# A change to a kernel

A Trainium2 kernel in raw Bass. Each change is traced through the code before it is run; then its result is given, and at the end why.

## The inputs

From the reference program:

~~~python
kernel_name = 'mk_conv_preact_d4_conv_nchw8_r4_adc212'
~~~

The reference program's inputs, by name, type and shape:

~~~text
x: float32 [2, 8, 256, 256]
L0_conv_w1: float32 [8, 256, 1024]
L0_conv_b1: float32 [8, 1024]
L0_conv_w2: float32 [8, 1024, 256]
L0_conv_b2: float32 [8, 256]
L1_conv_weight: float32 [8, 8, 3, 3]
L1_conv_bias: float32 [8]
L2_conv_w1: float32 [8, 256, 1024]
L2_conv_b1: float32 [8, 1024]
L2_conv_w2: float32 [8, 1024, 256]
L2_conv_b2: float32 [8, 256]
L3_conv_w1: float32 [8, 256, 1024]
L3_conv_b1: float32 [8, 1024]
L3_conv_w2: float32 [8, 1024, 256]
L3_conv_b2: float32 [8, 256]
~~~

## The kernel

This version passes the check below. Parts that the changes do not touch are left out, as marked.

~~~python
from contextlib import ExitStack
import concourse.bass as bass
import concourse.mybir as mybir
F32 = mybir.dt.float32
F32R = mybir.dt.float32r
ALU = mybir.AluOpType
ACT = mybir.ActivationFunctionType
AX = mybir.AxisListType
B, C, N, D, H = 2, 8, 256, 256, 1024
PART = 128
DC = D // PART
NC = N // PART
TOK = B * N
HT = H // PART
NPAIR = C // 2
LAYERS = 3
EXPERTS = LAYERS * C
BCOLS = C * HT + C * DC
GN_EPS = 1e-5
RING = 4
GROUPS = 2
SPAN = PART // GROUPS
SQUARE = 32
NSQ = PART // SQUARE
# ... lines 25 to 34 left out
BOTH = tuple(range(B))
HALVED = (C - 1, C)
PASSES = [(E, bs) for E in range(EXPERTS) for bs in (((0,), (1,)) if E in HALVED else (BOTH,))]
UNITS = HT * len(PASSES)
FINAL = len(PASSES) - 1
# ... lines 40 to 45 left out
def unit(p, t):
    return HT * p + t
def halved(p):
    return len(PASSES[p][1]) == 1
def width(p):
    return N * len(PASSES[p][1])
SPLITS = [(p, b) for p, (E, bs) in enumerate(PASSES) for b in bs]
def split_no(p, b):
    return SPLITS.index((p, b))
def evicted_by(p):
    return DC * (p + 1)
PA, PB, PC, PD = (pass_of(E, b) for E in HALVED for b in range(B))
def split_steps():
    at = {}
    for p, b in SPLITS[2:]:
# ... lines 61 to 67 stand in the diff
    return (0, 1, 4, 2, 3, 5, 6, 7)[k] if E == 0 else k
def split_by(E, k):
    return 8 * E + [chunk(E, i) for i in range(8)].index(k) + 1
def weight_steps():
    at = {0: [(0, 2)], 1: [(0, 3), (0, 4)], 2: [(0, 5), (0, 6)], 3: [(0, 7)]}
    for E in range(1, EXPERTS):
        p = first_pass(E) - 1
        steps = [unit(p, t) for t in range(HT)]
        if E == 1:
            steps = [3, 4, 4, 5, 5, 6, 7, 7]
        elif E == C:
            steps = [unit(q, t) for q in (PA, PB) for t in (1, 3, 5, 7)]
        elif E == C + 1:
            steps = [unit(PC, 7)] + [unit(PD, t) for t in range(1, 8)]
        for k, u in enumerate(steps):
            at.setdefault(u, []).append((E, k))
# ... lines 84 to 98 stand in the diff
    ((6,), (0,), 0, dict(early=unit(PA, 6), sums={6: unit(PB, 2)}, aggregate=unit(PB, 2), mean=unit(PB, 3),
                         variance=unit(PB, 4), eps=unit(PB, 4), scale=unit(PB, 5))),
    ((6,), (1,), 0, dict(early=unit(PB, 6))),
    ((0,), (0,), 0.5, {}),
    ((0,), (1,), 0.5, dict(sums={0: unit(PC, 2)}, aggregate=unit(PC, 2), mean=unit(PC, 4), variance=unit(PC, 5),
                           eps=unit(PC, 5), scale=unit(PC, 5))),
    ((2,), BOTH, 0.5, usual(PD, {2: unit(PD, 0)})),
    ((4, 6), BOTH, 0.5, usual(pass_of(10, 0), {6: unit(pass_of(9, 0), 4), 4: unit(pass_of(10, 0), 0)})),
    ((0, 2, 4), BOTH, 1, dict(sums={0: unit(pass_of(11, 0), 0), 2: unit(pass_of(13, 0), 0),
                                    4: unit(pass_of(14, 0), 3)},
                              aggregate=unit(pass_of(14, 0), 4), mean=unit(pass_of(14, 0), 5),
                              variance=unit(pass_of(14, 0), 6), eps=unit(pass_of(14, 0), 7),
# ... lines 111 to 116 stand in the diff
LAST_JOB = LAST_CONV_JOB[B - 1]
FIRST_JOB = LAST_JOB + 1
def jobs_at(stage, u):
    return [J for J, job in enumerate(JOBS) if job[3].get(stage) == u]
def made_by(E):
    return (-1, 0.5, 1)[E // C]
def place(of):
    return (-1, 0, 0.5, 1).index(of)
def job_of(E, b):
    e = E % C
    return next(J for J, job in enumerate(JOBS) if job[2] == made_by(E) and e - e % 2 in job[0] and b in job[1])
def weighed(J):
    return sum(len(job[0]) * len(job[1]) for job in JOBS[:J])
# ... lines 130 to 145 left out
def build(nc, x, w1, b1, w2, b2, cw, cb, out):
    x1_dram = nc.dram_tensor("x1_scratch", (C, DP, TOK), F32, kind="Internal").ap()
    with ExitStack() as ctx:
# ... lines 149 to 152 left out
        def sem(name):
            return ctx.enter_context(nc.semaphore(name))
# ... lines 155 to 157 left out
        XT = sb("XT", [PART, DC, C, B, N])
        W1raw = sb("W1raw", [PART, DC, H])
        W2raw = sb("W2raw", [PART, HT, D])
        W1h = sb("W1h", [PART, 2, DC, H], F32R)
        W1l = sb("W1l", [PART, 2, DC, H], F32R)
        W2h = sb("W2h", [PART, 2, HT, D], F32R)
        W2l = sb("W2l", [PART, 2, HT, D], F32R)
        XN = sb("XN", [PART, DC, B, N])
        Xh = sb("Xh", [PART, 2, DC, B, N], F32R)
        Xl = sb("Xl", [PART, 2, DC, B, N], F32R)
        ident = sb("ident", [PART, PART])
# ... lines 169 to 172 left out
        bias2_rows = sb("bias2_rows", [LAYERS * C * DC, PART])
        bias2_apart = sb("bias2_apart", [LAYERS * C * DC, PART])
        BT1 = sb("BT1", [PART, LAYERS, C * HT])
        BT2 = sb("BT2", [PART, LAYERS, C, DC])
        BN = sb("BN", [PART, NPAIR, B, 2, 6])
# ... lines 178 to 182 left out
        NEG = sb("NEG", [PART, LAYERS + 1, NPAIR, 2, B])
        RS = sb("RS", [PART, LAYERS + 1, NPAIR, B])
# ... lines 185 to 212 left out
        with ExitStack() as use:
            NAT = sb("NAT", [PART, NPAIR, B, 2, NC, D], F32, use)
        with ExitStack() as use:
            XFIN = sb("XFIN", [PART, 2, DC, B, N], F32, use)
            OUTT = sb("OUTT", [PART, B, NC * D], F32, use)
        XC = sb("XC", [PART, B, NBLK, NP])
        HR = sb("HR", [PART, 2, TOK])
        Hh = sb("Hh", [PART, RING, TOK], F32R)
        Hl = sb("Hl", [PART, RING, TOK], F32R)
        G1 = [bank(f"G1_{i}") for i in range(2)]
        ACC = [[bank(f"ACC_{i}_{m}") for m in range(DC)] for i in range(2)]
        STAT = bank("STAT")
# ... lines 225 to 231 stand in the diff
        consts, diag_zero = sem("consts"), sem("diag_zero")
        in_turned = sem("in_turned")
        in_tr, in_evac_act, in_evac_dve = sem("in_tr"), sem("in_evac_act"), sem("in_evac_dve")
        bias_moved, bias_tr, bias1_t, bias2_t = sem("bias_moved"), sem("bias_tr"), sem("bias1_t"), sem("bias2_t")
        bn_done, mv_done, mean_mm, dm_done = sem("bn_done"), sem("mv_done"), sem("mean_mm"), sem("dm_done")
        sq_done = sem("sq_done")
        q_done, var_mm, ve_done, rs_done, neg_done = (sem("q_done"), sem("var_mm"), sem("ve_done"), sem("rs_done"),
                                                     sem("neg_done"))
        whi, wlo = sem("whi"), sem("wlo")
        xn_done, xhi, xlo = sem("xn_done"), sem("xhi"), sem("xlo")
        g1_done, gelu_done, hhi, hlo, g2_done = (sem("g1_done"), sem("gelu_done"), sem("hhi"), sem("hlo"),
                                                 sem("g2_done"))
        evicted = sem("evicted")
        prep = sem("prep")
        x1_out, xc_in = sem("x1_out"), sem("xc_in")
        x1_last = [sem(f"x1_last{b}") for b in range(B)]
        xc_last = [sem(f"xc_last{b}") for b in range(B)]
        cst_done, pads = sem("cst_done"), sem("pads")
        chi, clo, conv_mm, cadded = sem("chi"), sem("clo"), sem("conv_mm"), sem("cadded")
        mean_fixed, signs_done, cb_done = sem("mean_fixed"), sem("signs_done"), sem("cb_done")
        cb_made, bt2b_done, signs_mm = sem("cb_made"), sem("bt2b_done"), sem("signs_mm")
        x2_in = [sem(f"x2_in{b}") for b in range(B)]
        out_evac = sem("out_evac")
        final_in, final_done, final_dve = sem("final_in"), sem("final_done"), sem("final_dve")
        out_st = [sem(f"out_st{b}") for b in range(B)]
# ... lines 257 to 265 left out
        def kept(J, t):
            es, bs, of, _ = JOBS[J]
            return t[:, place(of), es[0] // 2:es[0] // 2 + len(es)]
        def acc(p, m):
            return ACC[p % 2][m][:, 0:width(p)]
        def conv_bank(q):
            return (ACC[PC % 2] + [TR])[q % BANKS]
        def w1_loaded(E):
            return 16 * min(E, C - 1) + 16 * GROUPS * max(E + 1 - C, 0)
        def w2_columns(w, E):
            return w.rearrange("p t (c g i) -> p (t c) g i", c=DC, g=GROUPS)
        def w2_stored(w, E):
            if E < C or E == EXPERTS - 1:
# ... lines 279 to 285 stand in the diff
            return 16 * NSQ * e
        def same_slot(p):
            E, bs = PASSES[p]
# ... lines 289 to 298 stand in the diff
                        own = x[b, 2 * g + e, 0, SQUARE * k:SQUARE * (k + 1)]
# ... lines 300 to 306 stand in the diff
                    sp.dma_start(bias2_rows[C * DC * f:C * DC * (f + 1)], b2[f].rearrange("e (c p) -> (e c) p", p=PART)
                                 ).then_inc(bias_in, 16)
            def load_w1(E):
                f, e = divmod(E, C)
                wait(sp, wlo, split_by(E - 1, 3) if E else 0)
                if f == 0:
                    sp.dma_start(W1raw[:], w1[f][e].rearrange("(c p) h -> p c h", p=PART)).then_inc(w1_in, 16)
                    return
                for g in range(GROUPS):
                    sp.dma_start(W1raw[g:PART:GROUPS], w1[f][e].rearrange("(c g i) h -> g i c h", g=GROUPS, i=SPAN)[g]
                                 ).then_inc(w1_in, 16)
            def load_w2(E):
                f, e = divmod(E, C)
                wait(sp, wlo, 8 * E)
                sp.dma_start(W2raw[:], w2[f][e].rearrange("(t p) d -> p t d", p=PART)).then_inc(w2_in, 16)
            for e in range(2):
                sp.dma_start(NAT[:, 0, 0, e], x[0, e].rearrange("(c p) d -> p c d", p=PART)).then_inc(x_first[B * e], 16)
            for hh in range(2):
                sp.dma_start(W1raw[:, :, 512 * hh:512 * hh + 512],
                             w1[0][0][:, 512 * hh:512 * hh + 512].rearrange("(c p) h -> p c h", p=PART)
                             ).then_inc(w1_first[hh], 16)
                if hh == 0:
# ... lines 329 to 338 stand in the diff
            load_w1(2)
            load_squares(2, 1)
            load_w2(2)
            def load_conv():
                for i in range(C):
                    sp.dma_start(conv_rep[i:PART:C], cw[:, i].rearrange("o a b -> o (a b)").unsqueeze(0)
                                 .broadcast_to([ROWS, C, KS * KS])).then_inc(conv_in, 16)
                sp.dma_start(conv_out[:], cw.rearrange("o i a b -> o (i a b)").unsqueeze(0)
                             .broadcast_to([ROWS, C, C * KS * KS])).then_inc(conv_in, 16)
                sp.dma_start(conv_bias[:], cb.unsqueeze(0).broadcast_to([PART, C])).then_inc(conv_in, 16)
            def store_x1(e, bs, done):
                sp.wait_ge(evicted, evicted_by(pass_of(e, bs[-1])))
                cols = slice(bs[0] * N, (bs[-1] + 1) * N)
                rows = x1_dram[e, :, cols].rearrange("r (b n) -> r b n", n=N)
                for i, b in enumerate(bs):
                    sp.dma_start(rows[1:D + 1, i].rearrange("(c p) n -> p c n", p=PART), XT[:, :, e, b]
# ... lines 355 to 357 left out
                sp.dma_start(rows[0:1], XT[0:1, 0, e, bs[0]:bs[-1] + 1]).then_inc(done, 16)
            def load_xc(e, bs, stored, value, done):
                if e == 0:
                    sp.wait_ge(in_turned, B * C // 2)
                sp.wait_ge(stored, value)
                for b in bs:
# ... lines 364 to 366 left out
                    sp.dma_start(XC[e:PART:C, b, :, 1:N + 1], windows).then_inc(done, 16)
            def give_back(q):
                b, own = blocks(q)
                sp.wait_ge(cadded, q + 1)
# ... lines 371 to 399 left out
            def store_out(e, b, n):
                if e == C - 1 and b == B - 1:
                    sp.wait_ge(final_dve, 1)
                else:
                    sp.wait_ge(out_evac, 2 * n - 1 + b)
# ... lines 405 to 409 left out
                for k in range(NSQ):
                    own = out[b, e, 0, run * k:run * (k + 1)]
                    runs = bass.AP(tensor=own.tensor, offset=own.offset,
# ... lines 413 to 425 left out
            for b in range(B):
                sp.wait_ge(out_st[b], stored(C - 1) + 16)
        @block.gpsimd
        def _(pool):
            nc.gpsimd.memset(ident[:], 0.0).then_inc(diag_zero, 1)
# ... lines 431 to 445 left out
            def rstd(J):
                es, bs, of, _ = JOBS[J]
                pool.wait_ge(ve_done, J + 1)
                nc.gpsimd.tensor_tensor(kept(J, RS)[:, :, bs[0]:bs[-1] + 1], of_job(J, VE), of_job(J, half), ALU.pow
                                        ).then_inc(rs_done, 1)
# ... lines 451 to 456 left out
            for J in range(NJOBS):
                rstd(J)
                if J == 0:
                    pool.wait_ge(bias_in, 16 * 2 * LAYERS)
                    nc.gpsimd.tensor_copy(bias2_apart[:].rearrange("r (i g) -> r g i", g=GROUPS),
                                          bias2_rows[:].rearrange("r (g i) -> r g i", g=GROUPS)).then_inc(bias_moved, 1)
                for b in range(B):
                    if J == LAST_CONV_JOB[b]:
                        double_edges(b)
        @block.scalar
        def _(act):
# ... lines 468 to 475 stand in the diff
            def w_hi(E, k):
                par, free = E % 2, HT * (last_pass(E - 2) + 1) if E >= 2 else 0
                k = chunk(E, k)
                if k < 4:
                    hh, c = divmod(k, DC)
# ... lines 481 to 484 left out
                    wait(act, g1_done, free)
                    at = slice(hh * 512, hh * 512 + 512)
                    dst, src = W1h[:, par, c, at], W1raw[:, c, at]
                else:
# ... lines 489 to 493 left out
                    at = slice(2 * (k - 4), 2 * (k - 4) + 2)
                    dst, src = w2_stored(W2h[:, par, at], E), w2_columns(W2raw[:, at], E)
                nc.scalar.activation(dst, src, ACT.Copy).then_inc(whi, 1)
            def x_hi(p, b):
                E = PASSES[p][0]
                par = E % 2
                act.wait_ge(xn_done, split_no(p, b) + 1)
                if E >= 2:
                    act.wait_ge(g1_done, HT * (pass_of(E - 2, b) + 1))
                nc.scalar.activation(Xh[:, par, :, b], XN[:, :, b], ACT.Copy).then_inc(xhi, 1)
            def gelu(u):
# ... lines 505 to 507 left out
                act.wait_ge(g1_done, u + 1)
# ... lines 509 to 511 left out
                nc.scalar.activation(HR[:, u % 2, 0:n], G1[u % 2][:, 0:n], act_of_layer,
                                     bias=BT1[:, f, col:col + 1]).then_inc(gelu_done, 1)
                act.wait_ge(gelu_done, u + 1)
# ... lines 515 to 528 left out
            def give_back(q):
# ... lines 530 to 533 left out
                for j, n, c, g, i in rows_back(own.stop - 1):
                    nc.scalar.dma_start(XT[GROUPS * i + g:GROUPS * (i + n):GROUPS, c, :, b],
                                        XC[j * C:(j + n) * C, b, own.stop - 1, 1:N + 1]).then_inc(x2_in[b], 16)
            for e in range(2):
                nc.scalar.dma_start(NAT[:, 0, 1, e], x[1, e].rearrange("(c p) d -> p c d", p=PART)
                                    ).then_inc(x_first[B * e + 1], 16)
            act.wait_ge(consts, 2)
            nc.scalar.activation(gelu_table[:], half[:, 0], ACT.Gelu_apprx_tanh)
            for i in range(4):
# ... lines 543 to 555 stand in the diff
                E = PASSES[p][0]
                if u == unit(PC, 0):
                    for q in range(B * TILES):
                        conv_high(q)
                        if q >= BEHIND:
                            give_back(q - BEHIND)
                        if q == FIRST["round"]:
                            x_hi(PC, 0)
                    for q in range(B * TILES - BEHIND, B * TILES):
                        give_back(q)
                gelu(u)
                for weight in WEIGHTS_AT.get(u, ()):
# ... lines 568 to 573 stand in the diff
                                 ).then_inc(out_evac, 1)
        @block.vector
        def _(dve):
            def x_evac(i):
                e, b = divmod(i, B)
                dve.wait_ge(in_tr, i + 1)
                nc.vector.tensor_copy(XT[:, :, e, b], bank_of(i)[:].rearrange("p (c n) -> p c n", c=DC)
                                      ).then_inc(in_evac_dve, 1)
# ... lines 582 to 598 stand in the diff
                        elif of == 0.5:
                            dve.wait_ge(x2_in[b], 16 * PIECES_BACK)
                        elif of == 1:
                            dve.wait_ge(evicted, evicted_by(pass_of(C + e + i, b)))
                        nc.vector.bn_stats(BN[:, e // 2, b, i], XT[:, :, e + i, b]).then_inc(bn_done, 1)
                        summed[0] += 1
                if of == 0.5:
                    dve.wait_ge(bn_done, summed[0])
                    for b in bs:
                        dve.wait_ge(cb_done, b + 1)
                        for i in channels:
                            at = BN[:, e // 2, b, i, 1:5:3]
                            nc.vector.tensor_scalar(at, at, CB[:, e + i, b:b + 1], None, ALU.add).then_inc(mean_fixed, 1)
                            fixed[0] += 1
            def aggregate(J):
                es, bs, of, _ = JOBS[J]
                dve.wait_ge(bn_done, summed[0])
                wait(dve, mean_fixed, fixed[0])
                for k, e in enumerate(es):
                    for b in bs:
                        nc.vector.bn_aggr(MV[:, k, b], BN[:, e // 2, b].rearrange("p i s -> p (i s)")).then_inc(mv_done, 1)
            def deviate(J):
                es, bs, of, _ = JOBS[J]
# ... lines 622 to 625 left out
                if of != 0.5:
                    nc.vector.tensor_scalar(neg[:, :, 0], stat(J, 0), -1.0, None, ALU.mult).then_inc(neg_done, 1)
                else:
                    bias = CB[:, es[0]:es[-1] + 2, bs[0]:bs[-1] + 1].rearrange("p (k i) b -> p k i b", i=2)
                    nc.vector.tensor_tensor(neg, bias, stat(J, 0).unsqueeze(2).broadcast_to([PART, len(es), 2, len(bs)]),
                                            ALU.subtract).then_inc(neg_done, 1)
                dve.wait_ge(dm_done, J + 1)
                nc.vector.tensor_tensor(of_job(J, SQ), of_job(J, DM), of_job(J, DM), ALU.mult).then_inc(sq_done, 1)
                dve.wait_ge(sq_done, J + 1)
                nc.vector.tensor_tensor(of_job(J, Q), of_job(J, SQ), mv[:, :, :, 1], ALU.add).then_inc(q_done, 1)
            def add_eps(J):
                dve.wait_ge(var_mm, J + 1)
                wait(dve, rs_done, J)
                nc.vector.tensor_scalar(of_job(J, VE), stat(J, 1), GN_EPS, None, ALU.add).then_inc(ve_done, 1)
            def w_lo(E, k):
                par = E % 2
                dve.wait_ge(whi, 8 * E + k + 1)
                k = chunk(E, k)
                if k < 4:
                    hh, c = divmod(k, DC)
                    at = slice(hh * 512, hh * 512 + 512)
                    dst, src, high = W1l[:, par, c, at], W1raw[:, c, at], W1h[:, par, c, at]
                else:
                    at = slice(2 * (k - 4), 2 * (k - 4) + 2)
                    dst, high = w2_stored(W2l[:, par, at], E), w2_stored(W2h[:, par, at], E)
                    src = w2_columns(W2raw[:, at], E)
                nc.vector.tensor_tensor(dst, src, high.bitcast(F32), ALU.subtract).then_inc(wlo, 1)
            def norm(p, b):
                E = PASSES[p][0]
                J = job_of(E, b)
                l, g = place(made_by(E)), E % C // 2
                i = E % 2 if made_by(E) == 0.5 else 0
                dve.wait_ge(neg_done, J + 1)
# ... lines 659 to 667 stand in the diff
                n = width(u // HT)
                dve.wait_ge(hhi, u + 1)
                nc.vector.tensor_tensor(Hl[:, u % RING, 0:n], HR[:, u % 2, 0:n],
                                        Hh[:, u % RING, 0:n].bitcast(F32), ALU.subtract).then_inc(hlo, 1)
            def evict(p, bs=None):
                E, bs = PASSES[p][0], bs or PASSES[p][1]
                f, e = divmod(E, C)
                dve.wait_ge(g2_done, HT * (p + 1))
# ... lines 676 to 678 left out
                for m in range(DC):
                    for part in parts:
                        own = slice(part[0], part[-1] + 1)
                        first = part[0] - PASSES[p][1][0]
                        cols = slice(first * N, (first + len(part)) * N)
                        at = XT[:, m, e, own]
                        dst = XFIN[:, E % 2, m, own] if f == LAYERS - 1 else at
                        bias = BT2B[:, part[0], e, m:m + 1] if f == 1 else BT2[:, f, e, m:m + 1]
                        ins = nc.vector.scalar_tensor_tensor(dst, acc(p, m)[:, cols].rearrange("p (b n) -> p b n", n=N),
                                                             bias, at, ALU.add, ALU.add)
                    ins.then_inc(evicted, 1)
            def turn_out(E, b):
                n = E - 2 * C
                dve.wait_ge(evicted, evicted_by(len(PASSES) - EXPERTS + E))
                wait(dve, out_st[b], stored(n))
                for c in range(DC):
                    dst = OUTT[:, b].rearrange("p (s c g o) -> p c s o g", c=DC, g=GROUPS, o=SQUARE // GROUPS)[:, c]
                    ins = nc.vector.transpose(dst, XFIN[:, E % 2, c, b].rearrange("p (i s) -> p s i", i=SQUARE))
                ins.then_inc(out_evac, 1)
            def add_final_bias():
                e = C - 1
                for m in range(DC):
                    at = XT[:, m, e]
                    nc.vector.tensor_scalar(at, at, BT2[:, LAYERS - 1, e, m:m + 1], None, ALU.add).then_inc(final_in, 1)
            def to_partitions(b):
                dve.wait_ge(neg_done, LAST_CONV_JOB[b] + 1)
                dve.wait_ge(rs_done, LAST_CONV_JOB[b] + 1)
                nc.vector.tensor_tensor(of_group[:], RS[:, place(0), :, b], group[:], ALU.mult).then_inc(cst_done, 1)
                dve.wait_ge(cst_done, 2 * b + 1)
                nc.vector.tensor_reduce(CST[:, b:b + 1], of_group[:], AX.X, ALU.add).then_inc(cst_done, 1)
            def biases_of(b):
# ... lines 710 to 714 left out
                nc.vector.tensor_tensor(shifted[:], signs[:], shift[:].unsqueeze(1).broadcast_to([PART, C, NPAIR]),
                                        ALU.mult).then_inc(cb_made, 1)
                dve.wait_ge(cb_made, 3 * b + 2)
                nc.vector.tensor_reduce(CB[:, :, b], shifted[:], AX.X, ALU.add).then_inc(cb_made, 1)
                dve.wait_ge(cb_made, 3 * b + 3)
                nc.vector.tensor_tensor(CB[:, :, b], CB[:, :, b], conv_bias[:], ALU.add).then_inc(cb_done, 1)
                dve.wait_ge(cb_done, b + 1)
                nc.vector.tensor_tensor(BT2B[:, b], BT2[:, 1], CB[:, :, b].unsqueeze(2).broadcast_to([PART, C, DC]),
                                        ALU.add).then_inc(bt2b_done, 1)
# ... lines 724 to 739 left out
            def signs_of_pairs():
# ... lines 741 to 749 left out
                nc.vector.tensor_reduce(own_sum[:], own_sign[:], AX.X, ALU.add).then_inc(signs_done, 1)
                dve.wait_ge(signs_done, 4)
                nc.vector.scalar_tensor_tensor(own_apart[:], channel[:].unsqueeze(2).broadcast_to([PART, C, NPAIR]),
                                               conv_mean[:, 0:1],
                                               own_sum[:].unsqueeze(1).broadcast_to([PART, C, NPAIR]),
                                               ALU.mult, ALU.mult).then_inc(signs_done, 1)
            def signs_everywhere():
                dve.wait_ge(signs_mm, 1)
                nc.vector.tensor_scalar(signs[:], STAT[:, 64:64 + C * NPAIR].rearrange("p (o g) -> p o g", o=C),
                                        float(C), None, ALU.mult).then_inc(signs_done, 1)
            def band(kh):
# ... lines 761 to 769 left out
                nc.vector.tensor_tensor(band_sum[:], band_tap[:, 0], band_tap[:, 1], ALU.add).then_inc(prep, 1)
                dve.wait_ge(prep, before + KS + 1)
                nc.vector.tensor_tensor(BAND[:, kh], band_sum[:], band_tap[:, 2], ALU.add).then_inc(prep, 1)
# ... lines 773 to 780 left out
            def conv_add(q):
# ... lines 782 to 784 left out
                at = XC[:, b, own, 1:N + 1]
                nc.vector.scalar_tensor_tensor(at, conv_bank(q)[:, 0:w * N].rearrange("p (k n) -> p k n", k=w),
                                               conv_mean[:, 0:1], at, ALU.mult, ALU.add).then_inc(cadded, 1)
            def beside_tile(q):
# ... lines 789 to 794 left out
                if q == LAST["mean"]:
                    deviate(LAST_JOB)
                if q == LAST["eps"]:
                    add_eps(LAST_JOB)
                if q == LAST["scale"]:
                    to_partitions(B - 1)
                if q == FIRST["sums"]:
                    sums(FIRST_JOB, 0)
                if q == FIRST["aggregate"]:
                    aggregate(FIRST_JOB)
                if q == FIRST["mean"]:
                    deviate(FIRST_JOB)
                if q == FIRST["eps"]:
                    add_eps(FIRST_JOB)
                if q == FIRST["scale"]:
# ... lines 810 to 843 stand in the diff
                    for q in range(B * TILES):
                        if q + 1 < B * TILES:
                            conv_low(q + 1)
                        conv_add(q)
                        beside_tile(q)
                if t == 2 and p > 0 and p != PC:
                    evict(p - 1)
                for J in jobs_at("aggregate", u):
                    if "early" in JOBS[J][3]:
                        sums(J, JOBS[J][0][0], (1,))
                        aggregate(J)
                h_lo(u)
                for weight in WEIGHTS_AT.get(u, ()):
                    w_lo(*weight)
# ... lines 858 to 866 stand in the diff
                            if steps.get("sums", {}).get(e) == u:
                                sums(J, e)
                                if steps["aggregate"] == u:
                                    aggregate(J)
                    if steps.get("mean") == u:
                        deviate(J)
                    if steps.get("eps") == u:
                        add_eps(J)
                    if steps.get("scale") == u:
                        for b in range(B):
# ... lines 877 to 885 stand in the diff
                if u == unit(FINAL - 1, 6):
                    add_final_bias()
                if E > 2 * C and t in (3, 5):
                    turn_out(E - 1, (t - 3) // 2)
                if u in TURNS:
                    turn_in(*divmod(TURNS.index(u) + 4 * B, 2 * B))
# ... lines 892 to 900 left out
                                  ).then_inc(final_dve, 1)
        @block.tensor
        def _(pe):
            def x_transpose(i):
# ... lines 905 to 914 stand in the diff
                        at = c * N + r * PART
                        ins = nc.tensor.transpose(dst[:, at:at + PART],
                                                  NAT[:, e // 2, b, e % 2, r, c * PART:(c + 1) * PART], ident[:])
                ins.then_inc(in_tr, 1)
            def stay_busy(n):
                for _ in range(n):
                    nc.tensor.matmul(G1[1][:, 0:PART], ident[:], ones_mean[:], start=True, stop=True)
# ... lines 922 to 926 left out
            def variance_over_partitions(J):
                pe.wait_ge(q_done, J + 1)
                pe.wait_ge(neg_done, J + 1)
                nc.tensor.matmul(stat(J, 1), ones_mean[:], of_job(J, Q), start=True, stop=True).then_inc(var_mm, 1)
            def g1(u):
                p, t = divmod(u, HT)
                E, bs = PASSES[p]
                par, n = E % 2, width(p)
                wait(pe, gelu_done, u - 1)
                col = slice(t * PART, (t + 1) * PART)
                parts = [(w, xx, c) for c in range(DC) for w, xx in ((W1l, Xh), (W1h, Xl), (W1h, Xh))]
                if t == 0:
                    parts = [(w, Xh, c) for c in range(DC) for w in (W1l, W1h)] + [(W1h, Xl, c) for c in range(DC)]
                    pe.wait_ge(xhi, split_no(p, bs[-1]) + 1)
                    pe.wait_ge(wlo, split_by(E, 1))
                if t == HT // 2:
                    pe.wait_ge(wlo, split_by(E, 3))
                for i, (w, xx, c) in enumerate(parts):
                    if t == 0 and i == 2 * DC:
                        pe.wait_ge(xlo, split_no(p, bs[-1]) + 1)
                    rhs = xx[:, par, c, bs[0]:bs[-1] + 1].rearrange("p b n -> p (b n)")
# ... lines 948 to 953 stand in the diff
                pe.wait_ge(hhi, u + 1)
                if t % 2 == 0:
                    pe.wait_ge(wlo, split_by(E, 4 + t // 2))
# ... lines 957 to 962 stand in the diff
                        pe.wait_ge(cadded, B * TILES)
                high, low = Hh[:, u % RING, 0:n], Hl[:, u % RING, 0:n]
                for m in range(DC):
                    col = slice(m * PART, (m + 1) * PART)
# ... lines 967 to 969 left out
                for m in range(DC):
                    col = slice(m * PART, (m + 1) * PART)
                    ins = nc.tensor.matmul(acc(p, m), W2h[:, par, t, col], low, start=False, stop=t == HT - 1)
                ins.then_inc(g2_done, 1)
            def final_residual(b):
# ... lines 975 to 977 left out
                for r in range(NC):
                    for c in range(DC):
                        at = r * D + c * PART
# ... lines 981 to 983 left out
            def final_g2(u):
# ... lines 985 to 987 left out
                if t % 2 == 0:
                    pe.wait_ge(wlo, split_by(PASSES[FINAL][0], 4 + t // 2))
                pe.wait_ge(hlo, u + 1)
                for b in range(B):
                    for r in range(NC):
                        own = slice(b * N + r * PART, b * N + (r + 1) * PART)
                        for i, (high, w) in enumerate(((Hh, W2l), (Hh, W2h), (Hl, W2h))):
                            ins = nc.tensor.matmul(ACC[FINAL % 2][b][:, r * D:(r + 1) * D], high[:, u % RING, own],
                                                   w[:, par, t], start=False,
                                                   stop=t == HT - 1 and r == NC - 1 and i == 2)
                    if t == HT - 1:
                        ins.then_inc(final_done, 1)
                if t < HT - 1:
                    ins.then_inc(g2_done, 1)
            def conv_tile(q):
# ... lines 1003 to 1008 left out
                parts = [(xx, ring, kh) for xx, ring in ((Ch, HRING), (Cl, CRING)) for kh in range(KS)]
                for i, (xx, ring, kh) in enumerate(parts):
                    if i == KS:
                        pe.wait_ge(clo, q + 1)
                    ins = nc.tensor.matmul(conv_bank(q)[:, 0:w * N].rearrange("p (k n) -> p k n", k=w),
                                           BAND[:, kh].rearrange("p j o -> p (j o)"),
                                           xx[:, q % ring, 0:w, kh:kh + N], start=i == 0, stop=i == len(parts) - 1)
                ins.then_inc(conv_mm, 1)
            pe.wait_ge(consts, 3)
            stay_busy(5)
            for i in range(4):
                x_transpose(i)
            stay_busy(5)
# ... lines 1022 to 1039 stand in the diff
                if u == unit(PC, 0):
                    g2(u - 2)
                    conv_tile(0)
                    g2(u - 1)
                    for q in range(1, B * TILES):
                        conv_tile(q)
                        if q == LAST["mean"]:
                            mean_over_partitions(LAST_JOB)
# ... lines 1048 to 1063 stand in the diff
                    variance_over_partitions(J)
                if u == unit(6, 6):
                    pe.wait_ge(signs_done, 5)
                    nc.tensor.matmul(STAT[:, 64:64 + C * NPAIR], ones_mean[:],
                                     own_apart[:].rearrange("p o g -> p (o g)"), start=True, stop=True
                                     ).then_inc(signs_mm, 1)
                if u == unit(PA, 0):
# ... lines 1071 to 1093 left out
~~~

## The check

Each version is built for the chip and then run in the instruction-level simulator with its race detector on. The run must end, and the outputs must be finite and agree with the reference within bounds. A version can fail by a data race, a semaphore race, a deadlock, NaN or inf, wrong values, a read of memory that it has not written, or a refusal by the build. The simulator fills memory that was never written with NaN and refuses most reads of bytes that still belong to an earlier tile.

## Change 1, to the kernel above

~~~diff
--- before.py
+++ after.py
@@ -61,7 +61,7 @@
         if p == PD:
             at[unit(PC, 6)] = (p, b)
         elif p != PC:
-            at[unit(p - 1, (5 if p == 2 else 2) + 2 * b)] = (p, b)
+            at[unit(p - 1, (4 if p == 2 else 2) + 2 * b)] = (p, b)
     return at
 AHEAD = 2
 def chunk(E, k):
@@ -84,15 +84,15 @@
     return at
 SPLIT_AT = split_steps()
 WEIGHTS_AT = weight_steps()
-TURNS = (11, 13, 14, 15, 25, 27, 29, 31)
+TURNS = (9, 11, 13, 15, 25, 27, 29, 31)
 READ_BACK = {5: (0,), 6: (1, 2), 7: (3,), 8: (4, 5)}
 LAST = dict(evict=0, sums=1, aggregate=1, mean=3, eps=5, scale=6)
-FIRST = dict(sums=14, aggregate=14, mean=15, eps=16, scale=17, split=18, round=19)
+FIRST = dict(sums=13, aggregate=13, mean=14, eps=15, scale=16, split=17, round=18)
 def usual(p, sums):
     return dict(sums=sums, aggregate=unit(p, 1), mean=unit(p, 3), variance=unit(p, 5), eps=unit(p, 6), scale=unit(p, 7))
 JOBS = [
     ((0,), BOTH, -1, {}),
-    ((2,), BOTH, -1, dict(early=8, sums={2: 9}, aggregate=9, mean=10, variance=11, eps=12, scale=12)),
+    ((2,), BOTH, -1, dict(aggregate=7, mean=8, variance=10, eps=10, scale=11)),
     ((4,), BOTH, -1, usual(2, {4: unit(2, 0)})),
     ((6,), BOTH, -1, usual(4, {6: unit(4, 0)})),
     ((0, 2, 4), BOTH, 0, usual(PA, {0: unit(3, 0), 2: unit(5, 0), 4: unit(PA, 0)})),
@@ -111,6 +111,8 @@
                               scale=unit(pass_of(15, 0), 0))),
     ((6,), BOTH, 1, usual(pass_of(20, 0), {6: unit(pass_of(20, 0), 0)})),
 ]
+SECOND_SUMS = 3
+SECOND_TURN = 3
 PAIRS = 3
 NJOBS = len(JOBS)
 LAST_CONV_JOB = {b: max(J for J, (_, bs, of, _) in enumerate(JOBS) if of == 0 and b in bs) for b in range(B)}
@@ -225,7 +227,8 @@
         TR = bank("TR")
         ROT = [ACC[1][0], ACC[1][1], ACC[0][0], ACC[0][1]]
         x_first = [sem(f"x_first{i}") for i in range(2 * B)]
-        x_in = [sem(f"x_in{g}") for g in range(1, NPAIR)]
+        x_second = [sem(f"x_second{e}") for e in range(2)]
+        x_in = {g: sem(f"x_in{g}") for g in range(2, NPAIR)}
         w1_first = [sem(f"w1_first{hh}") for hh in range(2)]
         w2_first = [sem(f"w2_first{hh}") for hh in range(2)]
         w1_in, w2_in, bias_in, conv_in = sem("w1_in"), sem("w2_in"), sem("bias_in"), sem("conv_in")
@@ -279,7 +282,7 @@
                 return w2_columns(w, E)
             return w.rearrange("p t (c i g) -> p (t c) g i", c=DC, g=GROUPS)
         def bank_of(i):
-            return ROT[i % 4]
+            return ROT[i % 4 if i < 6 else i % 2]
         def evacuated(i):
             return (in_evac_dve, i // 2 - 2) if i % 2 == 0 else (in_evac_act, i // 2 + 3)
         def stored(e):
@@ -289,10 +292,10 @@
             return [pass_of(E - 2, b) for b in bs] if E >= 2 else []
         @block.sync
         def _(sp):
-            def load_x(g):
+            def load_second(e):
                 for b in range(B):
-                    sp.dma_start(NAT[:, g, b], x[b, 2 * g:2 * g + 2].rearrange("e (c p) d -> p e c d", p=PART)
-                                 ).then_inc(x_in[g - 1], 16)
+                    sp.dma_start(NAT[:, 1, b, e], x[b, 2 + e].rearrange("(c p) d -> p c d", p=PART)
+                                 ).then_inc(x_second[e], 16)
             def load_squares(g, e):
                 for b in range(B):
                     for k in range(NSQ):
@@ -300,7 +303,7 @@
                         runs = bass.AP(tensor=own.tensor, offset=own.offset,
                                        ap=[[N // SQUARE * D, SQUARE], [PART, N // SQUARE * DC], [1, SQUARE]])
                         sp.dma_start(NAT[SQUARE * k:SQUARE * (k + 1), g, b, e].rearrange("p c d -> p (c d)")
-                                     .rearrange("p (a r) -> p a r", r=SQUARE), runs).then_inc(x_in[g - 1], 16)
+                                     .rearrange("p (a r) -> p a r", r=SQUARE), runs).then_inc(x_in[g], 16)
             def load_biases():
                 for f in range(LAYERS):
                     sp.dma_start(bias1_rows[:, f, :], b1[f].rearrange("e (t p) -> (e t) p", p=PART)).then_inc(bias_in, 16)
@@ -329,10 +332,11 @@
                     load_biases()
                     for i in range(2 * B):
                         sp.wait_ge(x_first[i], 16)
-                    load_x(1)
+                    load_second(0)
                 sp.dma_start(W2raw[:, HT // 2 * hh:HT // 2 * (hh + 1)],
                              w2[0][0][H // 2 * hh:H // 2 * (hh + 1)].rearrange("(t p) d -> p t d", p=PART)
                              ).then_inc(w2_first[hh], 16)
+            load_second(1)
             load_w1(1)
             load_w2(1)
             load_squares(2, 0)
@@ -468,8 +472,6 @@
             def x_evac(i):
                 e, b = divmod(i, B)
                 act.wait_ge(in_tr, i + 1)
-                if i < 4:
-                    act.wait_ge(bn_done, i + 1)
                 src = bank_of(i)
                 nc.scalar.activation(XT[:, :, e, b], src[:].rearrange("p (c n) -> p c n", c=DC), ACT.Copy
                                      ).then_inc(in_evac_act, 1)
@@ -543,13 +545,11 @@
                 x_evac(i)
             for k in range(2):
                 w_hi(0, k)
-            for b in range(B):
-                x_hi(0, b)
-            act.wait_ge(bias_tr, LAYERS + 2)
+            x_hi(0, 0)
+            act.wait_ge(bias_tr, LAYERS)
             nc.scalar.activation(BT1[:], TR[:, 0:LAYERS * C * HT].rearrange("p (f c) -> p f c", f=LAYERS), ACT.Copy
                                  ).then_inc(bias1_t, 1)
-            for i in (4, 6):
-                x_evac(i)
+            x_evac(4)
             act.wait_ge(bias1_t, 1)
             for u in range(UNITS):
                 p, t = divmod(u, HT)
@@ -568,6 +568,8 @@
                     w_hi(*weight)
                 if u in SPLIT_AT:
                     x_hi(*SPLIT_AT[u])
+                if u == SECOND_TURN:
+                    x_evac(6)
             act.wait_ge(final_done, 1)
             act.wait_ge(out_st[0], stored(C - 1))
             nc.scalar.activation(OUTT[:, 0], ACC[FINAL % 2][0][:], ACT.Copy
@@ -582,17 +584,22 @@
             def turn_in(g, i):
                 e, b = divmod(i, B)
                 if i == 0:
-                    dve.wait_ge(x_in[g - 1], 16 * 2 * B * NSQ)
+                    dve.wait_ge(x_in[g], 16 * 2 * B * NSQ)
                 src = NAT[:, g, b, e].rearrange("p c d -> p (c d)").rearrange("p (s c r) -> p c s r", c=DC, r=SQUARE)
                 for c in range(DC):
                     ins = nc.vector.transpose(XT[:, c, 2 * g + e, b].rearrange("p (i s) -> p s i", i=SQUARE), src[:, c])
                 ins.then_inc(in_turned, 1)
             summed, fixed = [0], [0]
+            def sums_of_rows(g, i):
+                e, b = divmod(i, B)
+                dve.wait_ge(*((x_first[i], 16) if g == 0 else (x_second[e], 16 * B)))
+                nc.vector.bn_stats(BN[:, g, b, e], NAT[:, g, b, e].rearrange("p c d -> p (c d)")).then_inc(bn_done, 1)
+                summed[0] += 1
             def sums(J, e, channels=(0, 1)):
                 _, bs, of, _ = JOBS[J]
                 for b in bs:
                     for i in channels:
-                        if of == -1 and e >= 4:
+                        if of == -1:
                             dve.wait_ge(in_turned, 2 * e - 4)
                         if of == 0:
                             dve.wait_ge(evicted, evicted_by(pass_of(e + i, b)))
@@ -659,9 +666,17 @@
                 dve.wait_ge(rs_done, J + 1)
                 nc.vector.tensor_scalar(XN[:, :, b], XT[:, :, E % C, b], NEG[:, l, g, i, b:b + 1],
                                         RS[:, l, g, b:b + 1], ALU.add, ALU.mult).then_inc(xn_done, 1)
+            def round_at_once(p, b):
+                E = PASSES[p][0]
+                J = job_of(E, b)
+                l, g = place(made_by(E)), E % C // 2
+                dve.wait_ge(neg_done, J + 1)
+                dve.wait_ge(rs_done, J + 1)
+                nc.vector.tensor_scalar(Xh[:, E % 2, :, b], XT[:, :, E % C, b], NEG[:, l, g, 0, b:b + 1],
+                                        RS[:, l, g, b:b + 1], ALU.add, ALU.mult).then_inc(xhi, 1)
             def x_lo(p, b):
                 par = PASSES[p][0] % 2
-                dve.wait_ge(xhi, split_no(p, b) + 1)
+                dve.wait_ge(xhi, split_no(p, b if p else B - 1) + 1)
                 nc.vector.tensor_tensor(Xl[:, par, :, b], XN[:, :, b],
                                         Xh[:, par, :, b].bitcast(F32), ALU.subtract).then_inc(xlo, 1)
             def h_lo(u):
@@ -810,34 +825,33 @@
                     norm(PC, 0)
                 if q == FIRST["split"]:
                     x_lo(PC, 0)
-            for i in range(4):
-                e, b = divmod(i, B)
-                dve.wait_ge(in_tr, i + 1)
-                nc.vector.bn_stats(BN[:, 0, b, e], ROT[i][:]).then_inc(bn_done, 1)
-                summed[0] += 1
+            for i in range(2 * B):
+                sums_of_rows(0, i)
             aggregate(0)
             deviate(0)
             add_eps(0)
             w_lo(0, 0)
             w_lo(0, 1)
             dve.wait_ge(in_evac_act, B * 2)
-            for b in range(B):
-                norm(0, b)
+            norm(0, 0)
+            round_at_once(0, 1)
+            norm(0, 1)
             for b in range(B):
                 x_lo(0, b)
-            for i in (5, 7):
-                x_evac(i)
-            dve.wait_ge(bias1_t, 1)
-            n = C * DC
-            for f in range(LAYERS):
-                at = LAYERS * C * HT + (f if f == 0 else LAYERS + f) * n
-                nc.vector.tensor_copy(BT2[:, f], TR[:, at:at + n].rearrange("p (e m) -> p e m", e=C)).then_inc(bias2_t, 1)
-            dve.wait_ge(bias2_t, LAYERS)
+            x_evac(5)
+            def take_biases():
+                dve.wait_ge(bias_tr, LAYERS + 2)
+                n = C * DC
+                for f in range(LAYERS):
+                    at = LAYERS * C * HT + (f if f == 0 else LAYERS + f) * n
+                    nc.vector.tensor_copy(BT2[:, f], TR[:, at:at + n].rearrange("p (e m) -> p e m", e=C)
+                                          ).then_inc(bias2_t, 1)
+                dve.wait_ge(bias2_t, LAYERS)
             for u in range(UNITS):
                 p, t = divmod(u, HT)
                 E = PASSES[p][0]
                 for J in jobs_at("aggregate", u):
-                    if u not in JOBS[J][3]["sums"].values():
+                    if u not in JOBS[J][3].get("sums", {}).values():
                         aggregate(J)
                 if u == unit(PC, 0):
                     conv_low(0)
@@ -858,9 +872,6 @@
                 for J in range(NJOBS):
                     es, bs, of, steps = JOBS[J]
                     if steps.get("early") == u:
-                        if u == 8:
-                            for i in (7, 8):
-                                dve.wait_ge(*evacuated(i))
                         sums(J, es[0], (0,))
                     if "early" not in steps:
                         for e in es:
@@ -877,9 +888,17 @@
                             if J == LAST_CONV_JOB[b]:
                                 to_partitions(b)
                 if u + 1 in SPLIT_AT:
+                    if SPLIT_AT[u + 1][0] == 2:
+                        dve.wait_ge(*evacuated(7))
+                        dve.wait_ge(*evacuated(8))
                     norm(*SPLIT_AT[u + 1])
                 if u in SPLIT_AT:
                     x_lo(*SPLIT_AT[u])
+                if u == SECOND_TURN:
+                    x_evac(7)
+                    take_biases()
+                if SECOND_SUMS <= u < SECOND_SUMS + 2 * B:
+                    sums_of_rows(1, u - SECOND_SUMS)
                 for b in range(B):
                     if u == (unit(PB, 6), unit(PC, 1))[b]:
                         biases_of(b)
@@ -905,10 +924,12 @@
                 e, b = divmod(i, B)
                 if i < 2 * B:
                     pe.wait_ge(x_first[i], 16)
-                elif i == 2 * B:
-                    pe.wait_ge(x_in[0], 32)
-                if i >= 4:
+                else:
+                    pe.wait_ge(x_second[e - 2], 16 * B)
+                if i in (4, 5):
                     pe.wait_ge(in_evac_act, i - 3)
+                elif i > 5:
+                    pe.wait_ge(*evacuated(i - 1))
                 dst = bank_of(i)
                 for c in range(DC):
                     for r in range(NC):
@@ -948,6 +969,21 @@
                     ins = nc.tensor.matmul(G1[u % 2][:, 0:n], w[:, par, c, col], rhs,
                                            start=i == 0, stop=i == len(parts) - 1)
                 ins.then_inc(g1_done, 1)
+            def first_steps():
+                pe.wait_ge(whi, 2)
+                pe.wait_ge(xhi, B)
+                for i, (w, xx) in enumerate(((W1h, Xh), (W1l, Xh), (W1h, Xl))):
+                    if i == 1:
+                        pe.wait_ge(wlo, split_by(0, 1))
+                    elif i == 2:
+                        pe.wait_ge(xlo, B)
+                    for u in range(2):
+                        for c in range(DC):
+                            ins = nc.tensor.matmul(G1[u][:], w[:, 0, c, u * PART:(u + 1) * PART],
+                                                   xx[:, 0, c].rearrange("p b n -> p (b n)"),
+                                                   start=i == 0 and c == 0, stop=i == 2 and c == DC - 1)
+                        if i == 2:
+                            ins.then_inc(g1_done, 1)
             def g2(u):
                 p, t = divmod(u, HT)
                 E, par, n = PASSES[p][0], PASSES[p][0] % 2, width(p)
@@ -957,6 +993,8 @@
                 if t == 0:
                     wait(pe, evicted, evicted_by(p - 2))
                     if p == 0:
+                        pe.wait_ge(in_evac_act, 2 * B)
+                    if p == 1:
                         for i in (7, 8):
                             pe.wait_ge(*evacuated(i))
                     if p == PC:
@@ -1022,18 +1060,21 @@
             mean_over_partitions(0)
             stay_busy(3)
             variance_over_partitions(0)
-            stay_busy(5)
             pe.wait_ge(bias_in, 16 * 2 * LAYERS)
             for f in range(LAYERS):
                 nc.tensor.transpose(TR[:, f * C * HT:(f + 1) * C * HT], bias1_rows[:, f, :],
                                     ident[0:C * HT, 0:C * HT]).then_inc(bias_tr, 1)
-            n = LAYERS * C * DC
-            pe.wait_ge(bias_moved, 1)
-            for i, rows in enumerate((bias2_rows, bias2_apart)):
-                at = LAYERS * C * HT + i * n
-                nc.tensor.transpose(TR[:, at:at + n], rows[:], ident[0:n, 0:n]).then_inc(bias_tr, 1)
-            for i in range(4, 8):
+            for i in (4, 5):
                 x_transpose(i)
+            stay_busy(2)
+            first_steps()
+            def turn_biases():
+                n = LAYERS * C * DC
+                pe.wait_ge(bias1_t, 1)
+                pe.wait_ge(bias_moved, 1)
+                for i, rows in enumerate((bias2_rows, bias2_apart)):
+                    at = LAYERS * C * HT + i * n
+                    nc.tensor.transpose(TR[:, at:at + n], rows[:], ident[0:n, 0:n]).then_inc(bias_tr, 1)
             for u in range(UNITS):
                 p, t = divmod(u, HT)
                 E = PASSES[p][0]
@@ -1048,16 +1089,23 @@
                         if q == LAST["mean"] + 1:
                             variance_over_partitions(LAST_JOB)
                         if q == FIRST["mean"]:
+                            pe.wait_ge(gelu_done, unit(PC, 0))
+                            stay_busy(6)
                             mean_over_partitions(FIRST_JOB)
                         if q == FIRST["mean"] + 1:
                             variance_over_partitions(FIRST_JOB)
-                g1(u)
+                if u >= 2:
+                    g1(u)
                 if p == FINAL and t >= 2:
                     final_g2(u - 2)
                 elif u >= 2 and not (p == PC and t < 2):
                     g2(u - 2)
                 if p == FINAL and t < B:
                     final_residual(t)
+                if u == SECOND_TURN:
+                    for i in (6, 7):
+                        x_transpose(i)
+                    turn_biases()
                 for J in jobs_at("mean", u):
                     mean_over_partitions(J)
                 for J in jobs_at("variance", u):
~~~

### Trace

Step 1, the hunks in order.
- split_steps: pass 2 splits move from units 5+8, 7+8 to 12 and 14.
- TURNS now starts 9, 11, 13, 15. FIRST moves one tile earlier. Job 1 (channels 2, 3) loses `early` and `sums`: aggregate=7, mean=8, variance=10, eps=10, scale=11.
- SECOND_SUMS = SECOND_TURN = 3.
- Semaphores x_second[2]; x_in becomes a dict for g=2, 3.
- bank_of: i<6 uses ROT[i%4], 6 and 7 use ROT[0], ROT[1] (ACC[1][0], ACC[1][1]).
- load_second(e) replaces load_x(1).
- ACT: x_evac loses the bn_done wait; only x_hi(0,0) stays; BT1 waits bias_tr>=3; x_evac(4) stays, x_evac(6) goes to u=3.
- DVE: sums_of_rows, round_at_once, x_lo wait, prologue, take_biases, loop additions.
- PE: x_transpose waits, first_steps, g2 waits, prologue order, turn_biases, a gelu_done wait at PC.

Step 2, input loads and statistics. x_first[i] with i = 2e+b reaches 16. `load_second(e)` issues B=2 DMAs on x_second[e], total 32 = 16*B, and every wait is for the total. `sums_of_rows` reads NAT[:, g, b, e], NC*D = 512 elements, and writes BN[:, g, b, e]. The old statistic read ROT[i], the transposed 512 elements of the same channel. BN holds per-partition statistics which ones_mean then averages over partitions; rows or transposed rows give the same 65536 values, 512 per partition. Equal weights, so the group mean and variance agree.

Step 3, prologue of DVE. Four bn_stats, bn_done=4, summed=4. aggregate(0) waits bn_done>=4. Job 1: sums_of_rows(1, i) at u=3..6, i=0..3, summed=8. At u=7 the top of the loop meets jobs_at("aggregate", 7)=[1]; `.get("sums", {})` is empty, so aggregate(1) waits bn_done>=8. MV is reused by job 1 after job 0; deviate(0) ran long before, with mean_mm consuming it. Left-out lines hold any wait on MV; job 0 was followed by job 1 previously also, and var steps for job 0 finished before norm(0,0) via rs_done.
The later loop: `if "early" not in steps: for e in es: if steps.get("sums", {})...` is safe. Job 0 with {} is harmless. Second `"early" in JOBS[J][3]` is false for job 1. The order of sums: job 2 has sums at unit(2,0)=16. Condition `of == -1` with e=4: in_turned>=4; e=6: >=8. Turns at 9, 11, 13, 15 give in_turned 4 at u=15, before 16 in DVE order. Second four by u=31, sums of 6 at unit(4,0)=32. Both close.

Step 4, job 1 timing. DVE: mean at 8 (deviate waits mean_mm or similar, then dm_done), PE mean_over_partitions(1) at u=8 after g1(8) and g2(6). DVE at u=8 has done h_lo(8) before deviate. PE g1(8) waits gelu_done>=7, xhi and wlo for expert 1, xlo at split_no(1)+1. Where does pass 1 split? SPLITS[2:] includes (1,0), (1,1): p=1 gives unit(0, 2+2b) = 2, 4. norm((1,0)) runs at DVE u=1, x_lo at u=2; norm((1,1)) at u=3, x_lo at u=4. Expert 1 uses job 0 and XT[:, :, 1, b], evacuated by i=2, 3.
Variance: PE u=10 waits q_done>=2, done in DVE deviate at u=8. eps at 10: DVE waits var_mm>=2 at u=10, after h_lo(10). PE variance(1) at u=10 comes after g1(10), g2(8). g2(8) needs hlo 9, done. scale=11 to_partitions only for LAST_CONV_JOB. Pass 2 normalised at u=11 (SPLIT_AT 12): rs_done>=2 from Pool after ve_done>=2. No cycle. Pool's J=0 step waits bias_in then makes bias_moved, then rstd(1).

norm(2,0) at DVE u=11 reads XT[:, :, 2, b], evacuated by i=4 (ACT) and 5 (DVE); 6 (ACT) and 7 (DVE) fill XT[:, :, 3, b]. `evacuated(7)`: odd, (in_evac_act, 3+3=6); evacuated(8): (in_evac_dve, 2). Does the numbering hold? ACT evacuates 0,1,2,3 then 4, 6: in_evac_act totals 6. DVE evacuates 5, 7: in_evac_dve=2. So all turned. These waits sit before both norm(2,b).
x_hi(2,0) at ACT u=12 waits xn_done and g1_done >= HT*(pass_of(0,b)+1)=8. The XN buffer: norm(2,0) overwrites XN[:, :, 0] after x_lo(1,0) read it on DVE, lines 659 onward, in the diff, carry waits; spacing is larger than one unit. The change 13 to 12 keeps order.
WEIGHTS_AT for u=12 and whether DVE w_lo precedes does not cross this.

Step 6, x_transpose waits. i=4: `pe.wait_ge(x_second[0], 32)`, and in (4,5): in_evac_act >= 1, then 2. bank_of(4)=ROT[0], holding transpose 0, evacuated by ACT 1st; bank_of(5)=ROT[1], evacuated 2nd. Good. i=6: evacuated(5) = (in_evac_act, 5): ACT's fifth is i=4, which sat in ROT[0]=bank_of(6). Good. i=7: evacuated(6)=(in_evac_dve, 1): DVE's first is i=5, in ROT[1]. Good.
x_evac(i) on DVE: wait in_tr>=6, bank ROT[1]; on ACT for i=4 in_tr>=5, ROT[0]. PE writes ROT[1] while ACT reads ROT[0], separate banks.

Step 7, banks ACC[1] against g2. ROT[0], ROT[1] = ACC[1][0], ACC[1][1]; ROT[2], ROT[3] = ACC[0][*]. g2(0), p=0 writes ACC[0]: waits in_evac_act>=4, so 2 and 3 are out. Did DVE read ACC[0]? No longer. g2(8), p=1 writes ACC[1]: waits both evacuations, i.e. 6 and 7 out. ACT x_evac(6) at u=3, DVE at u=3; closed.
At PE u=3: g1(3), g2(1), x_transpose(6) waits ACT's x_evac(4), in the prologue. Fine. PE may run g1 beyond; ACT at u=3 x_evac(6) waits in_tr>=7 after PE's g1(3); ACT gelu(3) waited g1_done>=4. No cycle. DVE u=3: x_evac(7) waits in_tr>=8, take_biases waits bias_tr>=5.

Step 8, biases in TR. PE writes bias1 transposes (3), ACT reads at bias_tr>=3, PE `turn_biases` waits bias1_t>=1 before writing the same bank. Bias2 transposes then DVE reads at bias_tr>=5; transposes are 48 columns each: 192+96 fit. BT2 first read is evict(0) at DVE t=2 of p=1, u=10, after u=3 in order, with bias2_t waited. biases_of reads BT2 later. PE next writes TR in conv_tile at PC. DVE no longer waits bias1_t but it reads only after PE's own wait. Does bias1's ACT read collide with PE writing? Closed by bias1_t. TR used by stat? STAT is a separate bank.
fp32 transposes set bits, with default start; no accumulation.

Step 9, first_steps. PE waits whi>=2, xhi>=2. W1h[:,0,c,0:512] for c=0,1 comes from chunks 0,1 with k<4: divmod gives hh=0, c=0,1, so whi 2 covers columns 0..255. Order chunk(0,k): k itself for 0, 1. split_by(0,1)=2: wlo>=2. G1[0] and G1[1] each accumulate: start at i=0, c=0 and stop at i=2, c=1. Different banks, so interleaved groups are independent. Full width 512. Product order hh, lh, hl matches. g1_done is incremented once per u, total 2. g1(2) waits gelu_done>=1. The stay_busy writes G1[1] on the same engine before; ACT reads of G1[1] none yet. stay_busy(2) before first_steps: fine. `stay_busy(6)` at PC, FIRST["mean"] writes G1[1]: the added `gelu_done >= unit(PC,0)` says all prior units left G1. G1[1] then gets g1(PC unit) with start. g1_done(u-1) has been issued before. ACT at unit(PC,0) runs all conv_high before gelu(unit(PC,0)); gelu_done=unit(PC,0) is reached after prior gelu. Good.

Step 10, xhi counting. xhi is incremented by ACT x_hi(0,0) and DVE round_at_once(0,1): two engines on one semaphore. Waits: PE xhi>=2, and x_lo(0,b): `split_no(p, b if p else B - 1) + 1` = 2 for both. So no wait asks for 1. Then x_hi(1,0) is the third; is it ordered after the DVE's increment? ACT waits xn_done>=3. xn_done: norm(0,0)=1, norm(0,1)=2, norm(1,0)=3 at DVE u=1. x_lo(0,0) waited xhi>=2 in between on DVE, hence the third is after the second. A detector sees wait value 2 met by both together only. Closed.
round_at_once writes Xh F32R from DVE, XN[:, :, 1] then from norm: Xl = XN − Xh, rounding on output as with ACT copy. DVE rounds Hl, Xl into F32R already. Both instructions compute the same fp32. i index 0 in NEG is the right place for made_by −1, as norm uses i=0. It increments no xn_done, so counts hold. E=0, no reuse of Xh.

Step 11, XT reads in the prologue. DVE waits in_evac_act>=4 before norm. ACT x_evac(0..3) waits in_tr only. No bn_stats reads ROT, so dropping bn_done removes nothing needed. x_lo(0,0) on DVE waits ACT x_hi(0,0), which waits xn_done>=1; ACT first did w_hi(0,0..1). w_lo(0,0) waits whi>=1. ACT then waits bias_tr>=3; PE gives these after variance(0), wait bias_in. PE mean(0) waits DVE. No cycle. DVE x_evac(5) waits in_tr>=6: PE transpose 5 needs in_evac_act>=2 and x_second[0]. Sync: load_second(0) is inside hh==0, behind only the waits for the x_first loads, which depend on no compute. load_second(1) precedes load_w1(1), whose wait is on wlo split_by(0,3)=4-ish. Fine.
PE first_steps then needs xlo>=2, given by DVE before x_evac(5). xlo in g1 counts unaffected.

Step 12, DVE u=0..3 against PE. DVE u=0: h_lo(0) needs hhi 1 from ACT, which passes x_evac(4), bias1_t, gelu(0), g1_done>=1. DVE x_evac(5) precedes; PE transposes 4, 5 precede first_steps. ACT loop weights at u=1: w_hi(0,3),(0,4); g1(4) needs split_by(0,3) in DVE at u=1. g2(0) needs wlo split_by(0,4), chunk listed at position 2 (order 0,1,4,2,3): w at u=0 (0,2). Good.
sums_of_rows(1, 0) at DVE u=3 waits x_second[0]; i=2 waits x_second[1] at u=5. PE at u=3 x_transpose(6) waits x_second[1], plain DMA. NAT group 1 is not overwritten until `load_xc` fills XC, which shares its space; `load_xc` for e == 0 first waits for in_turned B * C // 2 = 8, so the users of NAT at TURNS 31 finish before that.

Step 13, turn_in moved to u=9. `x_in[g]` for g=2 waits 16*2*B*NSQ=256: load_squares(2,0) and (2,1), 2*2*4=16 DMAs, 256. The sync queue: load_squares(2,1) stands after load_w1(2), which waits wlo >= split_by(1,3). Expert 1 weight steps: [3,4,4,5,5,6,7,7]; its k=3 at position 3 is u=5. So before 9. No deadlock. Divmod(TURNS.index(u)+8, 4) gives (2,0).. as before.

Step 14, FIRST one tile earlier. sums(FIRST_JOB,0) at q=13 for `((0,),(0,),0.5)` waits x2_in[0] >= 16*PIECES_BACK. ACT gives back q-BEHIND after conv_high(q), and SP gives back others. The constants BEHIND, TILES, BANKS and give_back are left out. For a cycle: x2_in[0] needs give_back of all b=0 tiles, B*TILES tiles total; `FIRST["round"]` must be 18 < B*TILES. If TILES is 11 (NBLK left out), b=0's last tile is about 10, given back by ACT after conv_high(10+BEHIND). conv_high(q) may wait for conv_mm from older tiles, which wait cadded; DVE at q=13 has done conv_low(14) and conv_add(13). So ACT can reach about conv_high(14) or beyond by HRING. The deciding lines are unseen; one tile of slack is used. ACT x_hi(PC,0) after conv_high(18) needs norm(PC,0), and DVE norm follows at FIRST["scale"]/"split" tile; norm's key in line 809 is scale=16, then x_lo at q=17 waits xhi of PC, which ACT does after conv_high(18) and give_back(18-BEHIND)! Before the change: split=18, round=19, the same offset of one. conv_high(18) needs at most ring space and XC inputs; give_back needs cadded of 18-BEHIND+1, satisfied if BEHIND>=1. DVE at q=17 has done conv_low(18). Relation preserved.
PE mean(FIRST_JOB) at q=14 after conv_tile(14), DVE deviate at q=14 after conv_add(14), before conv_add(15); PE variance at conv_tile(15), which must have a bank free: bank of 15 with BANKS=3 was tile 12. clo for 15 was made by conv_low(15) at DVE q=14. add_eps at 15. Closed.

Step 15, weighing. All counters agree on printed lines. Remaining risks are the unseen slack for x2_in at q=13 and the MV or DM reuse waits. The riskiest new access is the pair of writers on Xh and xhi, closed by `b if p else B - 1` together with `pe.wait_ge(xhi, B)`. A second is ACC[1] for transposes 6 and 7, closed by the p == 1 wait on evacuated(7) and (8). The forecast is a pass.

Verdict before the run: it passes the check (chance of passing: 77 in 100).

### Result

The version failed with a data race.

~~~text
RaceCondition: Single-core race (core 0)
READ(XN) without proper synchronization with prior op WRITE(XN) which is DVE instruction #16, but this READ is only synchronized with DVE instructions through #15.
Prior Instruction I-2559 : DVE TensorScalarPtr wait:S[rs_done]>=1 out=[dt.float32@XN_set+256:[[1024, 128], [512, 2], [1, 256]]] in=[dt.float32@XT_set+256:[[8192, 128], [4096, 2], [1, 256]], dt.float32@NEG_set+1:[[64, 128], [1, 1]], dt.float32@RS_set+1:[[32, 128], [1, 1]]] op0=AluOpType.add reverse0=False op1=AluOpType.mult reverse1=False apply_transpose=False is_tensor_scalar_addr=False is_scalar_tensor_tensor=False is_tensor_tensor_scan=False negate_second_output=False  update:S[xn_done]++1
Current Instruction I-2563 : DVE TensorTensor wait:S[xhi]>=2 out=[dt.float32r@Xl_set+256:[[2048, 128], [512, 2], [1, 256]]] in=[dt.float32@XN_set+256:[[1024, 128], [512, 2], [1, 256]], dt.float32@Xh_set+256:[[2048, 128], [512, 2], [1, 256]]] op=AluOpType.subtract  update:S[xlo]++1
~~~

## Trying a fix

The message names I-2563, the `x_lo(0, 1)` subtraction, which reads the half of XN written by I-2559, `norm(0, 1)`. The write is DVE instruction #16, and the read is synchronized only through #15. In the prologue `round_at_once(0, 1)` raises xhi without reading XN, and the other xhi increment comes from `x_hi(0, 0)`, which waits only for `xn_done` 1, raised by `norm(0, 0)`. So xhi reaches 2 before `norm(0, 1)` need finish. Formerly `x_hi(0, 1)` waited for `xn_done` 2. The change that set this off is the pair `round_at_once(0, 1)`, `norm(0, 1)` with no wait on the latter. A repair can make the DVE wait for `xn_done` 2 before `x_lo(0, 1)`. Later passes still go through `x_hi`, so the wait belongs in the prologue.

~~~diff
--- before.py
+++ after.py
@@ -837,4 +837,5 @@
             round_at_once(0, 1)
             norm(0, 1)
+            dve.wait_ge(xn_done, B)
             for b in range(B):
                 x_lo(0, b)
~~~

The count `B` is 2, reached exactly when `norm(0, 0)` and `norm(0, 1)` have completed; the next increment comes from `norm(1, 0)`, behind the wait in DVE order. Both producers stand before the wait and need nothing after it, so no cycle arises, and no count changes. What remains is a second fault hidden by this early one, most likely in the conv stretch, where FIRST moved one tile earlier beside left-out waits. Chance of passing: 82 in 100.

The patched version passed the check.

The run confirms that `dve.wait_ge(xn_done, B)` cures the reported race and that the hidden fault the forecast weighed did not appear in the check; the patched version was not run on a chip. For `x_lo(0, 0)` the wait asks for one more `xn_done` than its own operand needs, so that call is ordered after `norm(0, 1)` as well. A wait between the two `x_lo` calls would order only the second.

## Why change 1 failed

The deciding rule is on the VectorE page of the Trainium skill: the drain after a DVE instruction does not make a same-engine read-after-write safe, so issue order alone does not cover `XN[:, :, 1]`. Before the change, the round trip through ACT's `x_hi(0, 1)` covered it.

Harm on a chip is unclear. `x_lo(0, 0)` stands between write and read, and the page measured that one intervening DVE op removed staleness in its cases.

The trace in hindsight. Step 10 went wrong. It saw that `round_at_once` "increments no xn_done, so counts hold" and took matching counts for proof of order. It checked who raises `xhi` for the Xh operand, but never asked which wait covers the other operand of `x_lo(0, 1)`. The removed loop over `x_hi(0, b)` was the place to ask what else its waits had proved. Step 11 looked at the prologue's XT reads and passed over XN, and step 15 named `b if p else B - 1` as a closing line, though for `x_lo(0, 1)` that line orders only Xh.

Step 11 also gave `split_by(0,3)` as about 4. With the order (0, 1, 4, 2, 3, 5, 6, 7), chunk 3 has index 4, so the value is 5; nothing turned on it. Step 9 said that the product order of `first_steps` matches, but `g1` begins with `W1l` times `Xh` and `first_steps` begins with `W1h` times `Xh`; only the set of three products is the same, and the patched version passed with it.

To carry over. When a step is removed or moves to another engine, list each operand of every later reader that waited on that step, and find the wait that proves the operand's own writer complete. A wait that came through the removed step goes with it, and DVE issue order does not replace it.
